# A change to a kernel

A Trainium2 kernel in raw Bass. Each change is traced through the code before it is run; then its result is given, and at the end why.

## The inputs

From the reference program:

~~~python
kernel_name = 'mk_gnn_preln_d4_gnn_r32_743ca8'
~~~

The reference program's inputs, by name, type and shape:

~~~text
x: float32 [625, 512]
src: int32 [20000]
dst: int32 [20000]
edge_type_10: int32 [20000]
edge_weight: float32 [20000]
node_vec1: float32 [625, 1]
L0_gnn_W1: float32 [512, 512]
L0_gnn_b1: float32 [512]
L0_gnn_W2: float32 [512, 512]
L0_gnn_b2: float32 [512]
L1_gnn_W1: float32 [512, 64]
L1_gnn_b1: float32 [64]
L1_gnn_W2: float32 [64, 512]
L1_gnn_b2: float32 [512]
L2_gnn_f_w1: float32 [64, 16]
L2_gnn_f_b1: float32 [16]
L2_gnn_f_w2: float32 [16, 16]
L2_gnn_f_b2: float32 [16]
L2_gnn_s1_w: float32 [4, 16, 512]
L2_gnn_s1_b: float32 [4, 512]
L2_gnn_b1_w: float32 [4, 16, 512]
L2_gnn_b1_b: float32 [4, 512]
L2_gnn_wq: float32 [4, 512, 512]
L2_gnn_bq: float32 [4, 512]
L2_gnn_wk: float32 [4, 512, 512]
L2_gnn_bk: float32 [4, 512]
L2_gnn_wv: float32 [4, 512, 512]
L2_gnn_bv: float32 [4, 512]
L2_gnn_wo: float32 [4, 512, 512]
L2_gnn_bo: float32 [4, 512]
L2_gnn_s2_w: float32 [4, 16, 512]
L2_gnn_s2_b: float32 [4, 512]
L2_gnn_b2_w: float32 [4, 16, 512]
L2_gnn_b2_b: float32 [4, 512]
L2_gnn_m_w1: float32 [4, 512, 512]
L2_gnn_m_b1: float32 [4, 512]
L2_gnn_m_w2: float32 [4, 512, 512]
L2_gnn_m_b2: float32 [4, 512]
L3_gnn_Wq: float32 [2, 512, 512]
L3_gnn_bq: float32 [2, 512]
L3_gnn_Wk: float32 [2, 512, 512]
L3_gnn_bk: float32 [2, 512]
L3_gnn_Wv: float32 [2, 512, 512]
L3_gnn_bv: float32 [2, 512]
L3_gnn_Ws: float32 [2, 512, 512]
L3_gnn_bs: float32 [2, 512]
L3_gnn_W1: float32 [512, 1024]
L3_gnn_b1: float32 [1024]
L3_gnn_W2: float32 [1024, 512]
L3_gnn_b2: float32 [512]
L3_gnn_ln_g: float32 [512]
L3_gnn_ln_b: float32 [512]
~~~

## The kernel

This version passes the check below. Parts that the changes do not touch are left out, as marked.

~~~python
from contextlib import ExitStack
import concourse.bass as bass
import numpy as np
from concourse import mybir
FP32, F32R = mybir.dt.float32, mybir.dt.float32r
BF16, FP16, I32 = mybir.dt.bfloat16, mybir.dt.float16, mybir.dt.int32
ALU = mybir.AluOpType
ACT = mybir.ActivationFunctionType
N, D, E = 625, 512, 20000
TILES, R = 5, 125
C = D // 128
H2 = 314
W = 2 * H2
# ... lines 14 to 25 left out
ET = E // R
CHUNKS = 5
CT = ET // CHUNKS
PACK = 4096.0
ROUND = 1.5 * 2 ** 23
class Jobs:
    def __init__(self, ring, names, times=1):
# ... lines 33 to 35 left out
        self.before = list(counts)
        self.uses = [sum(i % SLOTS == s for i in range(len(names))) for s in range(SLOTS)]
        counts[:] = [b + times * n for b, n in zip(counts, self.uses)]
    def count(self, name, it):
        s, k = self.at[name]
        return it * self.uses[s] + (self.before[s] + k)
    def wait_filled(self, eng, name, it=0):
        s = self.at[name][0]
        eng.wait_ge(self.filled[s], self.count(name, it) + 1)
        return s
    def wait_drained(self, eng, name, it=0):
        eng.wait_ge(self.drained[self.at[name][0]], self.count(name, it) + 1)
    def acquire(self, eng, name, it=0):
        n = self.count(name, it)
        if not isinstance(n, int) or n > 0:
            eng.wait_ge(self.drained[self.at[name][0]], n)
        return self.at[name][0]
class Steps:
    def __init__(self, sem, per_body=0):
        self.sem, self.per_body, self.n, self.it = sem, per_body, 0, 0
# ... lines 56 to 58 left out
    def done(self, ins):
        ins.then_inc(self.sem, 1)
        self.n += 1
    def wait(self, eng):
        eng.wait_ge(self.sem, self.it * self.per_body + self.n)
# ... lines 64 to 83 left out
def build(nc, a, out):
    sizes = dict(res=10240, mask=12576, w0=16384, w1=16384, w2=16384, yt=20480, qk=20096, v=20480,
                 p=12576, pt=25120, ot=20096, ws=8192, cond=2528, rows=6144, small=4096)
# ... lines 87 to 91 left out
    def sb(name, region, shape, dtype=FP32, skip=0):
        return nc.alloc_sbuf_tensor_at(name, shape, dtype, offset=at[region] + skip, align_bytes=16)
# ... lines 94 to 103 left out
    def wide(s, p0=0, p1=128):
        return ps[s][p0:p1, :].rearrange("p (a b) -> p a b", a=2)[:, :, 0:H2]
# ... lines 106 to 134 left out
    vtmp = sb("vtmp", "ot", [R, 2, D])
# ... lines 136 to 142 left out
    pt = pair("pt", "pt", [R, TILES, W])
    ot = pair("ot", "ot", [128, C, W])
    rows = [sb(f"row{n}", "rows", [R, D], FP32, n * D * 4) for n in range(3)]
    cond = sb("cond", "cond", [128, W], F32R)
    ws_raw = sb("ws_raw", "ws", [128, 2, D])
    ws = sb("ws", "ws", [128, 2, D], F32R, 2 * D * 4)
    def sem(name):
        return nc.alloc_semaphore(name)
# ... lines 151 to 153 left out
    def own(eng):
        eng.sem_inc(s_own, 1)
# ... lines 156 to 165 left out
    def pe_wide(pe, jobs, name, it, lhs, rhs, count, m=128, ready=None, parts=(0, 1)):
        s = jobs.acquire(pe, name, it) if 0 in parts else jobs.at[name][0]
        for half in parts:
            ins = matmul3(pe, ps[s][0:m, 512 * half:512 * half + H2], lhs,
                          lambda j, kk: rhs(j, kk)[:, H2 * half:H2 * half + H2], count, None if half else ready)
# ... lines 171 to 178 left out
            ins = pe.transpose(ps[s][0:rows_out, 128 * b:128 * b + rows_in], source(b),
                               ident[0:rows_in, 0:rows_in])
        ins.then_inc(jobs.filled[s], 1)
    def t_slice(t):
        return slice(t * R, (t + 1) * R)
    def proj(weights, act):
        return (lambda c: (lambda i, kk: weights[i][:, kk, c * 128:(c + 1) * 128])), (lambda j, kk: act[j][:, kk, :])
    def split_weights(pool, steps, slot, split_sem, pieces=range(C), cols=D):
        for kk in pieces:
            own(pool)
            steps.done(pool.tensor_scalar(w[slot][0][:, kk, 0:cols], w_raw[slot][:, kk, 0:cols], 1.0, 1.0,
                                          ALU.mult, ALU.mult))
            steps.wait(pool)
            pool.tensor_tensor(w[slot][1][:, kk, 0:cols], w_raw[slot][:, kk, 0:cols],
                               w[slot][0][:, kk, 0:cols].bitcast(FP32), ALU.subtract).then_inc(split_sem, 1)
    def dve_stats(dve, steps, t, source, stats_done):
        steps.done(dve.bn_stats(stats[:, t, :], source))
        steps.wait(dve)
        own(dve)
        dve.bn_aggr(mv[:, t, :], stats[:, t, :]).then_inc(stats_done, 1)
    def pool_rstd(pool, steps, t, rstd_done):
        own(pool)
        steps.done(pool.tensor_scalar(rstd[:, t:t + 1], mv[:, t, 1:2], EPS, 1.0, ALU.add, ALU.mult))
        steps.wait(pool)
        steps.done(pool.tensor_tensor(rstd[:, t:t + 1], rstd[:, t:t + 1], neg_half[:, :], ALU.pow))
        steps.wait(pool)
        own(pool)
        pool.tensor_scalar(nmr[:, t:t + 1], mv[:, t, 0:1], rstd[:, t:t + 1], -1.0, ALU.mult,
                           ALU.mult).then_inc(rstd_done, 1)
    def act_hi(act, jobs, name, it, out_ap, in_ap, hi_done, bias=0.0):
        jobs.wait_filled(act, name, it)
        act.activation(out_ap, in_ap, ACT.Identity, bias=bias).then_inc(hi_done, 1)
    def pe_scores(pe, jobs, h, t, it, qs, ks, r0, r1):
        pe_wide(pe, jobs, f"s{h}_{t}", it, lambda i, kk: qs[i][r0:r1, t_slice(t)], lambda j, kk: ks[j][r0:r1, :], 1, R)
    def pe_prob_transposes(pe, jobs, u, it, units, scaled):
        pe.wait_ge(scaled, it * units + u + 1)
        pe_transposes(pe, jobs, f"t{u // TILES}_{u % TILES}", it,
                      lambda b: prob[:, u % RING_P, b * R:(b + 1) * R], TILES, R, R)
    def pe_values(pe, jobs, h, c, it):
        for part, tile in ((0, 2), (1, TILES - 1)):
            jobs.wait_drained(pe, f"t{h}_{tile}", it)
            if part == 0:
                own(pe)
            pe_wide(pe, jobs, f"pv{h}", it, lambda i, kk: v[i][:, kk, c * 128:(c + 1) * 128],
                    lambda j, kk: pt[j][:, kk, :], TILES, parts=(part,))
    def dve_scores(dve, jobs, u, it, scale):
        name = f"s{u // TILES}_{u % TILES}"
        s = jobs.wait_filled(dve, name, it)
        o = u % SMALL_RING
        own(dve)
        dve.tensor_tensor_reduce(out=halves(prob[:, u % RING_P, :]), in0=wide(s, 0, R),
                                 in1=halves(mask[:, u % TILES, :]), scale=-scale, scalar=1e20, op0=ALU.add,
                                 op1=ALU.min, accum_out=low[:, o:o + 1]).then_inc(jobs.drained[s], 1)
    def act_exp(act, jobs, u, it, exp_done):
        jobs.wait_drained(act, f"s{u // TILES}_{u % TILES}", it)
        o = u % SMALL_RING
        act.activation(prob[:, u % RING_P, :], prob[:, u % RING_P, :], ACT.Exp, bias=low[:, o:o + 1], scale=-1.0,
                       accum_out=denom[:, o:o + 1]).then_inc(exp_done, 1)
    def dve_inverse(dve, steps, u, it, units, exp_done, rinv_done):
        dve.wait_ge(exp_done, it * units + u + 1)
        o = u % SMALL_RING
        steps.done(dve.tensor_scalar(rinv[:, o:o + 1], denom[:, o:o + 1], 1e-16, None, ALU.add))
        steps.wait(dve)
        dve.reciprocal(rinv[:, o:o + 1], rinv[:, o:o + 1]).then_inc(rinv_done, 1)
    def pool_scale(pool, u, it, units, rinv_done, scaled):
        pool.wait_ge(rinv_done, it * units + u + 1)
        o = u % SMALL_RING
        own(pool)
        pool.tensor_scalar(prob[:, u % RING_P, :], prob[:, u % RING_P, :], rinv[:, o:o + 1], 1.0, ALU.mult,
                           ALU.mult).then_inc(scaled, 1)
    def pt_view(part, t):
        return pt[part][:, :, t_slice(t)]
    cnt = sb("cnt", "p", [R, TILES, W])
    ids = [sb(n, "rows", [R, ET], I32, skip) for n, skip in (("dst_i", 0), ("src_i", 640))]
    dstf = sb("dstf", "rows", [R, ET], FP32, 1280)
    srcf = sb("srcf", "rows", [R, ET], FP32, 1920)
    srcm = sb("srcm", "rows", [R, ET], FP32, 2560)
    srcv = sb("srcv", "rows", [R, ET], FP32, 3200)
    upper = sb("upper", "rows", [R, ET], FP32, 3840)
    node = sb("node", "qk", [R, W], FP16)
# ... lines 259 to 275 stand in the diff
    s_ws0 = [sem(f"l0_w{n}_split") for n in range(3)]
    def column(dst, src):
        return dst, src
    with nc.Block() as block:
        @block.sync
        def _(sp):
            sp.dma_start(ids[0][:], a["dst"].rearrange("(p t) -> p t", t=ET)).then_inc(s_ids, 16)
            sp.dma_start(ids[1][:], a["src"].rearrange("(p t) -> p t", t=ET)).then_inc(s_ids, 16)
            sp.dma_start(x[:], a["x"].rearrange("(t p) f -> p t f", p=R)).then_inc(s_x, 16)
            for n, name in enumerate(("L0_gnn_W1", "L0_gnn_W2")):
                sp.dma_start(w_raw[n][:], a[name].rearrange("(c p) n -> p c n", p=128)).then_inc(s_wl[n], 16)
            with nc.allow_non_contiguous_dma("bias columns"):
                for dst, name, pat in ((b0c, "L0_gnn_b1", 1), (bq2, "L2_gnn_bq", 2), (bk2, "L2_gnn_bk", 2),
                                       (bm2, "L2_gnn_m_b1", 2), (bq3, "L3_gnn_bq", 2), (bk3, "L3_gnn_bk", 2),
                                       (bs3, "L3_gnn_bs", 2), (b1c3, "L3_gnn_b1", 1)):
                    src = a[name] if pat == 1 else a[name].rearrange("b n -> (b n)")
                    sp.dma_start(dst[:], src.rearrange("(c p) -> p c", p=128)).then_inc(s_small, 16)
            sp.wait_ge(s_small, 8 * 16)
        @block.gpsimd
        def _(pool):
            steps = Steps(s_pa)
            pool.iota(node[:], [[1, W]], base=0, channel_multiplier=0,
                      allow_small_or_imprecise_dtypes=True).then_inc(s_node, 1)
            steps.done(pool.memset(ident[:], 0.0))
            steps.done(pool.memset(cnt[:], 0.0))
            steps.wait(pool)
            steps.done(pool.affine_select(out=ident[:], in_=ident[:], compare_op=ALU.not_equal, fill=1.0, base=0,
                                          pattern=[[-1, 128]], channel_multiplier=1))
            steps.done(pool.memset(neg_half[:], -0.5))
            steps.wait(pool)
            for m in range(TILES):
                block_m = cnt[:, m, t_slice(m)]
                pool.tensor_tensor(block_m, block_m, ident[0:R, 0:R], ALU.add).then_inc(s_zero, 1)
# ... lines 309 to 329 stand in the diff
            dve.wait_ge(s_ids, 32)
            dve.tensor_copy(dstf[:], ids[0][:]).then_inc(s_idf, 1)
            steps.done(dve.tensor_copy(srcf[:], ids[1][:]))
            steps.wait(dve)
            steps.done(dve.tensor_scalar(upper[:], srcf[:], float(H2), None, ALU.is_ge))
            steps.wait(dve)
            dve.tensor_scalar(srcv[:], upper[:], PACK - 1, 1.0, ALU.mult, ALU.add).then_inc(s_idf, 1)
            dve.scalar_tensor_tensor(out=srcm[:], in0=upper[:], scalar=-float(H2), in1=srcf[:], op0=ALU.mult,
                                     op1=ALU.add).then_inc(s_idf, 1)
            dve.wait_ge(s_idf, 3)
            dve.wait_ge(s_node, 1)
            def onehots(tile, o, first):
                if not first:
                    dve.wait_ge(s_ohu, tile - OH + 1)
                dve.tensor_scalar(oh_d[:, o, :], node[:], dstf[:, bass.ds(tile, 1)], None,
# ... lines 345 to 374 stand in the diff
                    for t in range(TILES):
# ... lines 376 to 382 stand in the diff
            for t in range(TILES):
                act.wait_ge(s_rs, t + 1)
                act.activation(res[:, t, :], x[:, t, :], ACT.Relu, bias=nmr[:, t:t + 1],
# ... lines 386 to 391 stand in the diff
                pe.wait_ge(s_oh, 2 * tile + 2)
                for m in range(TILES):
                    ins = pe.matmul(bank((c * TILES + m) % 8), oh_d[:, o, t_slice(m)], oh_s[:, o, :], start=start,
                                    stop=stop)
                ins.then_inc(s_ohu, 1)
# ... lines 397 to 403 stand in the diff
                    for o in range(OH):
                        edge_tile(c, j * OH + (c * CT + o), o, False, False)
                for o in range(OH):
                    ins = edge_tile(c, c * CT + CT - OH + o, o, False, o == OH - 1)
                pe.wait_ge(s_ohu, (c + 1) * CT)
                pe.sem_inc(s_cf, 1)
    bi = pair("bi", "pt", [R, TILES, W])
    ai_hi = sb("ai_hi", "ot", [R, TILES, W], F32R)
    ai_lo = sb("ai_lo", "ot", [R, 3, W], F32R, TILES * W * 4)
    ai_lo2 = sb("ai_lo2", "v", [R, 2, W], F32R, TILES * D * 4)
    def ai(part, t):
        return ai_hi[:, t, :] if part == 0 else ai_lo[:, t, :] if t < 3 else ai_lo2[:, t - 3, :]
    agg = pair("agg", "qk", [128, C, W])
    ft = pair("ft", "yt", [128, C, W])
    rtmp = sb("rtmp", "rows", [128, 2, W])
    b2row = sb("b2row", "cond", [R, D])
    ht1 = pair("ht1", "qk", [128, C, W])
    r_sum = sb("r_sum", "pt", [R, TILES, HID], FP32, 8 * W * 4)
    r_nat = pair("r_nat", "yt", [R, TILES, 128])
    r_act = sb("r_act", "yt", [R, TILES, HID], FP32, 2 * TILES * 128 * 4)
    b1row = sb("b1row", "yt", [R, HID], FP32, 2 * TILES * 128 * 4 + TILES * HID * 4)
    gt = pair("gt", "rows", [128, W])
    MASKS_AFTER_G, MASKS_AFTER_F = ((0, 1), (2, 3), (4,), (5, 6)), ((7,), (8,), (9,), ())
    W2COL = 4 * HID
    w_l1 = [t[:].rearrange("p c n -> p (c n)") for t in (w_raw[2], w[2][0], w[2][1])]
    scratch = sb("scratch", "v", [R, W], FP32, TILES * D * 4 + 2 * W * 4)
    one_row = sb("one_row", "v", [1, D], FP32, TILES * D * 4 + 3 * W * 4)
    noise = sb("noise", "pt", [64, W])
    phase = sb("phase", "pt", [64, W], FP32, W * 4)
    turns = sb("turns", "pt", [64, W], I32, 2 * W * 4)
    angle = sb("angle", "pt", [64, W], FP32, 3 * W * 4)
    emb = sb("emb", "pt", [64, W], FP32, 4 * W * 4)
    pre = sb("pre", "pt", [COND, W], FP32, 5 * W * 4)
    sig = sb("sig", "pt", [COND, W], FP32, 6 * W * 4)
    cond_hi = sb("cond_hi", "pt", [128, W], F32R, 7 * W * 4)
    CONST = 8 * W * 4 + TILES * HID * 4
    act1 = sb("act1", "pt", [32, W], FP32, CONST)
    f_w1 = sb("f_w1", "pt", [64, COND], FP32, CONST + W * 4)
    f_w2 = sb("f_w2", "pt", [COND + 1, 128], FP32, CONST + W * 4 + 64)
    f_b1 = sb("f_b1", "pt", [COND, 1], FP32, CONST + W * 4 + 592)
    freq = sb("freq", "pt", [64, 1], FP32, CONST + W * 4 + 624)
    quarter = sb("quarter", "pt", [64, 1], FP32, CONST + W * 4 + 656)
    shift = sb("shift", "pt", [64, 1], FP32, CONST + W * 4 + 688)
    TWO_PI_HIGH = 6.28125
    TWO_PI_LOW = 2 * np.pi - TWO_PI_HIGH
    names = [f"b{t}" for t in range(TILES)] + [f"g{c}" for c in range(C)] + [f"f{c}" for c in range(C)]
    tail = ["o0", "o1", "c1", "o2", "o3", "y0", "o4", "y1", "r", "y2", "y3", "y4", "c2", "ga"]
    names += tail
    names += [f"p{t}" for t in range(TILES)]
    ring = ([sem(f"slot{s}_filled") for s in range(SLOTS)], [sem(f"slot{s}_drained") for s in range(SLOTS)], [0] * SLOTS)
    jobs = Jobs(ring, names)
    s_hi, s_ai, s_relu, s_fd = sem("g_hi"), sem("g_ai_split"), sem("g_relu"), sem("g_f_split")
    s_row, s_xb, s_st, s_rs, s_hn = sem("g_rows"), sem("g_bias_added"), sem("g_stats"), sem("g_rstd"), sem("g_norm")
    s_pg, s_vg, s_w2, s_r, s_pad, s_w2z = (sem("g_pool_steps"), sem("g_dve_steps"), sem("g_w2_split"),
                                           sem("g_r_split"), sem("g_pads"), sem("g_w2_zeroed"))
    s_r1 = sem("g_b1row")
    s_in, s_k, s_fw, s_sp = sem("c_loaded"), sem("c_constants"), sem("c_f_w2_ready"), sem("spilled")
    s_max, s_ln, s_m = sem("c_clamped"), sem("c_logs"), sem("c_masks")
    s_ang, s_sin, s_ex, s_a1 = sem("c_angle"), sem("c_sin"), sem("c_exp"), sem("c_act1")
    s_c2, s_xs, s_wszero, s_wsz = sem("c_cond_hi"), sem("x_spilled"), sem("ws_zeroed"), sem("ws_constant_rows")
    s_wsl, s_wss, s_rows = sem("ws_loaded"), sem("ws_split"), [sem(f"row{n}_loaded") for n in range(3)]
    s_wl2 = [sem(f"l2_w{n}_loaded") for n in range(3)]
    s_wsp = [sem(f"l2_w{n}_split") for n in range(3)]
    def block_of(name, it):
        ap = a[name][bass.ds(it, 1)] if not isinstance(it, int) else a[name][it:it + 1]
        return ap
    def load_w(sp, n, name, it, loaded):
        sp.dma_start(w_raw[n][:], block_of(name, it).rearrange("a (c p) n -> p (a c) n", p=128)).then_inc(loaded[n], 16)
    def load_ws(sp, which, it):
        for quad in range(4):
            for n, kind in enumerate("sb"):
                sp.dma_start(ws_raw[32 * quad:32 * quad + COND, n, :],
                             block_of(f"L2_gnn_{kind}{which}_w", it).rearrange("a c n -> (a c) n")).then_inc(s_wsl, 16)
                sp.dma_start(ws_raw[32 * quad + COND:32 * quad + COND + 1, n, :],
                             block_of(f"L2_gnn_{kind}{which}_b", it)).then_inc(s_wsl, 16)
    WS_DMAS = 16
    def split_ws(pool, steps):
        own(pool)
        steps.done(pool.tensor_scalar(ws[:], ws_raw[:], 1.0, 1.0, ALU.mult, ALU.mult))
        for n, quad in enumerate((1, 3)):
            steps.wait(pool)
            rows_q = slice(32 * quad, 32 * quad + 32)
            steps.done(pool.tensor_tensor(ws[rows_q], ws_raw[rows_q], ws[rows_q].bitcast(FP32), ALU.subtract))
        steps.wait(pool)
# ... lines 488 to 490 left out
    with nc.Block() as block:
        @block.sync
        def _(sp):
# ... lines 494 to 521 left out
            sp.dma_start(mask_spill, cnt[:]).then_inc(s_sp, 16)
# ... lines 523 to 529 left out
        def _(pool):
            steps = Steps(s_pg)
            steps.done(pool.memset(one_row[:], 1.0))
            steps.wait(pool)
# ... lines 534 to 538 left out
            for t in range(TILES):
                steps.done(pool.tensor_scalar(ai(0, t), cnt[:, t, :], 1.0, 1.0, ALU.mult, ALU.mult))
                steps.wait(pool)
                pool.tensor_tensor(ai(1, t), cnt[:, t, :], ai(0, t).bitcast(FP32),
                                   ALU.subtract).then_inc(s_ai, 1)
            pool.wait_ge(s_row, 16)
            for t in range(TILES):
                pool.tensor_tensor(x[:, t, :], x[:, t, :], b2row[:], ALU.add).then_inc(s_xb, 1)
            pool.wait_ge(s_wl[2], 48)
            steps.done(pool.tensor_scalar(w_l1[1][:, 0:W2COL + D], w_l1[0][:, 0:W2COL + D], 1.0, 1.0, ALU.mult,
                                          ALU.mult))
            steps.wait(pool)
# ... lines 551 to 559 left out
            for quad in range(2):
                part = slice(32 * quad, 32 * quad + 32)
                steps.done(pool.iota(freq[part, :], [[0, 1]], base=1, channel_multiplier=1,
                                     allow_small_or_imprecise_dtypes=True))
                steps.done(pool.memset(quarter[part, :], 0.25 * quad))
                steps.done(pool.memset(shift[part, :], float(np.pi / 2) * quad))
                steps.wait(pool)
            pool.memset(noise[:, N:W], 0.0).then_inc(s_k, 1)
            pool.tensor_scalar(freq[:], freq[:], float(np.float32(2 * np.pi / 16)), 1.0, ALU.mult,
                               ALU.mult).then_inc(s_k, 1)
# ... lines 570 to 581 left out
            for part in yt:
                steps.done(pool.memset(part[:, :, N:W].bitcast(FP32), 0.0))
# ... lines 584 to 588 left out
            for part in pt:
                steps.done(pool.memset(part[:, :, N:W].bitcast(FP32), 0.0))
            steps.wait(pool)
        @block.scalar
        def _(act):
# ... lines 594 to 597 left out
            for t in range(TILES):
                s = jobs.wait_filled(act, f"b{t}")
                act.activation(mask[:, t, 0:N].rearrange("p (a b) -> p a b", a=TILES), blocks(s, TILES, R),
                               ACT.Copy).then_inc(s_hn, 1)
                act.activation(bi[0][:, t, 0:N].rearrange("p (a b) -> p a b", a=TILES), blocks(s, TILES, R),
                               ACT.Copy).then_inc(s_hi, 1)
# ... lines 604 to 631 left out
            act.activation(halves(cond[0:64, :]), wide(s, 0, 64), ACT.Copy).then_inc(s_c2, 1)
            act.activation(halves(cond_hi[64:128, :]), wide(s, 64, 128), ACT.Copy).then_inc(s_c2, 1)
# ... lines 634 to 640 left out
        def _(dve):
# ... lines 642 to 649 left out
            def make_mask(n):
                counts, over, t = (mask, SCALE2, n) if n < TILES else (cnt, SCALE3, n - TILES)
# ... lines 652 to 656 left out
                steps.done(dve.tensor_tensor(diagonal, diagonal, ident[0:R, 0:R], ALU.subtract))
                steps.wait(dve)
# ... lines 659 to 662 left out
                steps.done(dve.tensor_scalar(counts[:, t, :], counts[:, t, :], 0.0, NOEDGE, ALU.is_equal, ALU.mult))
                steps.wait(dve)
                dve.wait_ge(s_ln, n + 1)
                dve.scalar_tensor_tensor(out=counts[:, t, :], in0=scratch[:], scalar=over, in1=counts[:, t, :],
                                         op0=ALU.mult, op1=ALU.add).then_inc(s_m, 1)
            def embed_noise():
                dve.wait_ge(s_in, 48)
                dve.wait_ge(s_k, 4)
                steps.done(dve.tensor_scalar(phase[:], noise[:], freq[:, 0:1], None, ALU.mult))
                steps.wait(dve)
                steps.done(dve.tensor_scalar(turns[:], phase[:], float(1 / (2 * np.pi)), quarter[:, 0:1], ALU.mult,
                                             ALU.add))
                steps.wait(dve)
                steps.done(dve.scalar_tensor_tensor(out=angle[:], in0=turns[:], scalar=-TWO_PI_HIGH, in1=phase[:],
                                                    op0=ALU.mult, op1=ALU.add))
                steps.wait(dve)
                steps.done(dve.scalar_tensor_tensor(out=phase[:], in0=turns[:], scalar=-TWO_PI_LOW, in1=angle[:],
                                                    op0=ALU.mult, op1=ALU.add))
                steps.wait(dve)
                steps.done(dve.tensor_scalar(angle[:], phase[:], shift[:, 0:1], 3.14159, ALU.add, ALU.min))
                steps.wait(dve)
                dve.tensor_scalar(phase[:], angle[:], -3.14159, None, ALU.max).then_inc(s_ang, 1)
            def act_one():
                dve.wait_ge(s_ex, 1)
                steps.done(dve.tensor_scalar(sig[:], sig[:], 1.0, None, ALU.add))
                steps.wait(dve)
                steps.done(dve.reciprocal(sig[:], sig[:]))
                steps.wait(dve)
                dve.tensor_tensor(act1[0:COND, :], pre[:], sig[:], ALU.mult).then_inc(s_a1, 1)
# ... lines 692 to 699 left out
            for c in range(C):
                jobs.wait_drained(dve, f"f{c}")
                steps.done(dve.tensor_copy(ft[0][:, c, :], rtmp[:, c % 2, :]))
                steps.wait(dve)
# ... lines 704 to 709 left out
            def residual(name, t):
                s = jobs.wait_filled(dve, name)
                dve.tensor_tensor(x[:, t, :], ps[s][0:R, 0:D], x[:, t, :], ALU.add).then_inc(jobs.drained[s], 1)
# ... lines 713 to 727 left out
            dve.tensor_tensor(r_sum[:], ps[s][0:R, 0:TILES * HID].rearrange("p (a b) -> p a b", a=TILES),
                              b1row[:].rearrange("p (a b) -> p a b", a=1).to_broadcast([R, TILES, HID]),
                              ALU.add).then_inc(jobs.drained[s], 1)
            jobs.wait_drained(dve, "r")
            steps.done(dve.tensor_scalar(r_act[:], r_sum[:], 0.0, None, ALU.max))
            steps.wait(dve)
            steps.done(dve.tensor_copy(r_nat[0][:, :, 0:HID], r_act[:]))
            steps.wait(dve)
# ... lines 736 to 740 left out
            dve.tensor_tensor(halves(cond[64:128, :]), wide(s, 64, 128), halves(cond_hi[64:128, :].bitcast(FP32)),
# ... lines 742 to 747 left out
        def _(pe):
            for t in range(TILES):
                pe_transposes(pe, jobs, f"b{t}", 0, lambda b: cnt[:, b, t_slice(t)], TILES, R, R)
# ... lines 751 to 758 left out
            def condition(name):
                s = jobs.acquire(pe, name)
                for half in range(2):
                    cols = slice(half * H2, half * H2 + H2)
                    if name == "c1":
                        ins = pe.matmul(ps[s][0:COND, 512 * half:512 * half + H2], f_w1[:], emb[:, cols], start=True,
                                        stop=True)
                    else:
                        ins = pe.matmul(ps[s][:, 512 * half:512 * half + H2], f_w2[:], act1[0:COND + 1, cols],
# ... lines 768 to 821 left out
    def body(eng, run, last_differs):
        n = BLOCKS - 1 if last_differs else BLOCKS
        with eng.Fori(0, n) as it:
# ... lines 825 to 827 left out
    with nc.Block() as block:
# ... lines 829 to 860 left out
        def _(pool):
            steps = Steps(s_pm, POOL_STEPS)
            def run(it, more):
                steps.body(it)
                def add_row(n, t):
                    pool.wait_ge(s_hn, it * 2 * TILES + TILES)
                    pool.wait_ge(s_rows[n], it * 16 + 16)
                    pool.tensor_tensor(res[:, t, :], res[:, t, :], rows[n][:], ALU.add).then_inc(s_xb, 1)
# ... lines 869 to 898 left out
        def modulate(dve, steps, it, name, t, norm_index):
# ... lines 900 to 903 left out
            steps.done(dve.tensor_tensor(y1[:], xn[:, t % 2, :], ps[s][0:R, 0:D], ALU.mult))
            steps.wait(dve)
            dve.tensor_tensor(y2[:, t % 2, :], y1[:], ps[s][0:R, D:2 * D], ALU.add).then_inc(jobs.drained[s], 1)
        @block.vector
        def _(dve):
# ... lines 909 to 912 left out
            def run(it, more):
# ... lines 914 to 924 left out
                for name in before_p:
# ... lines 926 to 935 left out
                    elif kind == "v":
# ... lines 937 to 941 left out
                        dve.tensor_tensor(vtmp[:, t % 2, :], ps[s][0:R, 0:D], rows[0][:], ALU.add).then_inc(jobs.drained[s], 1)
# ... lines 943 to 946 left out
                    elif kind in "qk":
# ... lines 948 to 950 left out
                        dve.scalar_tensor_tensor(out=halves(buf[h % 2][1][:]), in0=wide(s),
                                                 scalar=bias[:, bass.ds(it * C + h, 1)],
                                                 in1=halves(buf[h % 2][0][:]).bitcast(FP32), op0=ALU.add,
# ... lines 954 to 964 left out
                    elif kind == "p":
                        h = int(name[2])
                        s = wait_hi(name)
                        dve.tensor_tensor(halves(ot[1][:, h, :]), wide(s), halves(ot[0][:, h, :]).bitcast(FP32),
# ... lines 969 to 973 left out
                for c in range(C):
# ... lines 975 to 977 left out
                    for t in range(c, TILES, C):
                        dve.wait_ge(s_hn, it * 2 * TILES + 2 * TILES)
                        dve.wait_ge(s_rows[2], it * 16 + 16)
                        dve.tensor_tensor(res[:, t, :], res[:, t, :], rows[2][:], ALU.add).then_inc(s_xb2, 1)
                    jobs.wait_drained(dve, f"f{c}", it)
                    steps.done(dve.tensor_copy(ht[0][:, c, :], ftmp[:, c % 2, :]))
                    steps.wait(dve)
# ... lines 985 to 994 left out
            def residual(dve, steps, it, name, t):
                s = jobs.wait_filled(dve, name, it)
                dve.tensor_tensor(res[:, t, :], ps[s][0:R, 0:D], res[:, t, :], ALU.add).then_inc(jobs.drained[s], 1)
# ... lines 998 to 1001 left out
        def _(act):
            def run(it, more):
                for name in before_p:
# ... lines 1005 to 1016 left out
                    elif kind == "v":
# ... lines 1018 to 1020 left out
                        act.activation(v[0][:, t, :], vtmp[:, t % 2, :], ACT.Copy).then_inc(s_vh, 1)
# ... lines 1022 to 1029 left out
                    elif kind == "p":
                        act_hi(act, jobs, name, it, halves(ot[0][:, int(name[2]), :]), wide(s), s_hi)
                for c in range(C):
                    act.wait_ge(s_wl2[2], it * 32 + 32)
                    act.activation(w[2][0][:, c, :], w_raw[2][:, c, :], ACT.Copy).then_inc(s_w2h, 1)
# ... lines 1035 to 1041 left out
        def _(pe):
            def weights_ready(n, it, which):
                pe.wait_ge(s_wsp[n], it * 2 * C + which * C)
            def run(it, more):
                lhs_q, rhs_y = proj(w[1], yt)
                lhs_k, _ = proj(w[2], yt)
                for name in names:
                    kind = name[0]
                    if kind == "n":
# ... lines 1051 to 1053 left out
                        for n in range(2):
                            ins = pe.matmul(ps[s][0:R, D * n:D * n + D], cond[:, t_slice(t)], ws[:, n, :], start=True,
# ... lines 1056 to 1086 left out
                    elif kind == "o":
# ... lines 1088 to 1090 left out
                        pe_natural(pe, jobs, name, it, lambda i, kk: ot[i][:, kk, t_slice(t)],
# ... lines 1092 to 1113 left out
    enc = sb("enc", "ot", [128, C, W])
    acc = sb("acc", "ot", [128, C, W], FP32, C * W * 4)
# ... lines 1116 to 1124 left out
    with nc.Block() as block:
# ... lines 1126 to 1145 left out
        def _(dve):
            steps = Steps(s_ve_)
            dve.wait_ge(s_x, 16)
            for t in range(TILES):
                dve.tensor_tensor(x[:, t, :], x[:, t, :], res[:, t, :], ALU.add).then_inc(s_sum, 1)
# ... lines 1151 to 1158 left out
        def _(act):
# ... lines 1160 to 1163 left out
            for t in range(TILES):
                s = jobs.wait_filled(act, f"a{t}")
                act.activation(enc[:, :, t_slice(t)], blocks(s, C), ACT.Copy).then_inc(s_enc, 1)
                act.activation(yt[0][:, :, t_slice(t)], blocks(s, C), ACT.Copy).then_inc(s_hi, 1)
# ... lines 1168 to 1184 left out
    def layers(eng, run):
        with eng.Fori(0, LAYERS - 1) as it:
            run(it, True)
        run(LAYERS - 1, False)
    def layers_alike(eng, run):
        with eng.Fori(0, LAYERS) as it:
# ... lines 1191 to 1193 left out
    with nc.Block() as block:
# ... lines 1195 to 1239 left out
        def _(dve):
            steps = Steps(s_vt, UNITS3)
            dve.sem_inc(s_xt, 1)
            def run(it):
# ... lines 1244 to 1258 left out
                for name in names:
# ... lines 1260 to 1262 left out
                    if kind == "v":
# ... lines 1264 to 1268 left out
                        dve.tensor_tensor(xn[:, t % 2, :], ps[s][0:R, 0:D], rows[0][:], ALU.add).then_inc(jobs.drained[s], 1)
# ... lines 1270 to 1273 left out
                    elif kind in "qk":
# ... lines 1275 to 1277 left out
                        dve.scalar_tensor_tensor(out=halves(buf[c % 2][1][:]), in0=wide(s),
                                                 scalar=bias[:, bass.ds(it * C + c, 1)],
                                                 in1=halves(buf[c % 2][0][:]).bitcast(FP32), op0=ALU.add,
# ... lines 1281 to 1293 left out
                    else:
# ... lines 1295 to 1298 left out
                        before = into_acc[c][:into_acc[c].index(name)]
                        if before:
                            jobs.wait_drained(dve, before[-1], it)
                        if kind == "w":
                            dve.scalar_tensor_tensor(out=halves(acc[:, c, :]), in0=wide(s),
                                                     scalar=bs3[:, bass.ds(it * C + c, 1)], in1=halves(acc[:, c, :]),
                                                     op0=ALU.add, op1=ALU.add).then_inc(jobs.drained[s], 1)
                        else:
                            dve.tensor_tensor(halves(acc[p0:p1, c, :]), wide(s, p0, p1), halves(acc[p0:p1, c, :]),
                                              ALU.add).then_inc(jobs.drained[s], 1)
# ... lines 1309 to 1315 left out
        def _(act):
            def run(it):
                act.wait_ge(s_xt, it * C + 1)
                for c in range(C):
                    act.activation(acc[:, c, :], enc[:, c, :], ACT.Copy).then_inc(s_acc, 1)
                for name in names:
                    kind = name[0]
                    s = jobs.at[name][0]
                    if kind == "v":
                        t = int(name[1])
                        jobs.wait_drained(act, name, it)
                        act.activation(v[0][:, t, :], xn[:, t % 2, :], ACT.Copy).then_inc(s_vh, 1)
# ... lines 1328 to 1335 left out
                for c in range(C):
# ... lines 1337 to 1339 left out
                    act.activation(yt[0][:, c, :], acc[:, c, :], ACT.Copy).then_inc(s_xh, 1)
# ... lines 1341 to 1377 left out
    z = sb("z", "pt", [R, TILES, D])
    nrm = sb("nrm", "pt", [R, TILES, D], FP32, TILES * D * 4)
# ... lines 1380 to 1395 left out
    with nc.Block() as block:
# ... lines 1397 to 1409 left out
        def _(pool):
# ... lines 1411 to 1416 left out
            for t in range(TILES):
                pool.tensor_tensor(xo[:, t, :], xo[:, t, :], res[:, t, :], ALU.add).then_inc(s_xs, 1)
                jobs.wait_filled(pool, f"a{t}")
                pool.tensor_tensor(nrm[:, t, :], nrm[:, t, :], rows[0][:], ALU.add).then_inc(s_nb, 1)
# ... lines 1421 to 1426 left out
        def _(dve):
            steps = Steps(s_vd_)
            def affine(t, n, out_ap):
# ... lines 1430 to 1432 left out
                steps.done(dve.tensor_tensor(y1[:], xn[:, t % 2, :], rows[1][:], ALU.mult))
                steps.wait(dve)
                dve.tensor_tensor(out_ap, y1[:], rows[2][:], ALU.add).then_inc(s_n, 1)
# ... lines 1436 to 1445 left out
            for c in range(2 * C):
                jobs.wait_drained(dve, f"f{c}")
                steps.done(dve.tensor_copy(ut[0][:, c, :], ftmp[:, c % 2, :]))
                steps.wait(dve)
# ... lines 1450 to 1452 left out
            def result(t):
                affine(t, 1, y2[:, t % 2, :])
                dve.wait_ge(s_n, TILES + t + 1)
                dve.tensor_tensor(xo[:, t, :], y2[:, t % 2, :], xo[:, t, :], ALU.add).then_inc(s_o, 1)
            for t in range(TILES):
                s = jobs.wait_filled(dve, f"p{t}")
                dve.tensor_tensor(z[:, t, :], ps[s][0:R, 0:D], nrm[:, t, :], ALU.add).then_inc(jobs.drained[s], 1)
# ... lines 1460 to 1469 left out
        def _(act):
            for t in range(TILES):
                s = jobs.wait_filled(act, f"n{t}")
                act.activation(z[:, t, :], ps[s][0:R, 0:D], ACT.Copy).then_inc(jobs.drained[s], 1)
# ... lines 1474 to 1538 left out
~~~

## The check

Each version is built for the chip and then run in the instruction-level simulator with its race detector on. The run must end, and the outputs must be finite and agree with the reference within bounds. A version can fail by a data race, a semaphore race, a deadlock, NaN or inf, wrong values, a read of memory that it has not written, or a refusal by the build. The simulator fills memory that was never written with NaN and refuses most reads of bytes that still belong to an earlier tile. The race detector takes semaphore waits and drains, with what follows from them, as order. Queue order serves between TensorE's matmuls and transposes, except in the row-tile case below; on another engine it does not order a compute instruction's write after an earlier compute instruction's read, whatever the distance. It also counts as data races, when nothing orders them, two engines on one PSUM bank and 32-partition quadrant, reads included; two matmuls from different row tiles of one tiling mode into one bank and quadrant; and two Pool instructions in which different Q7 cores both read or both write the same 16 partitions, the cores being counted from each operand's start partition. A wait on an engine's compute instruction covers its earlier compute instructions. Most reads of SBUF or PSUM bytes last written under another tensor's name are refused, padding included.

## Change 1, to the kernel above

~~~diff
--- before.py
+++ after.py
@@ -259,17 +259,27 @@
     OH = 4
     oh_d = sb("oh_d", "qk", [R, OH, W], BF16, 1280)
     oh_s = sb("oh_s", "qk", [R, OH, H2], BF16, 1280 + OH * W * 2)
-    above = sb("above", "ws", [R, 2, H2])
-    below = sb("below", "ws", [R, 2, H2], FP32, 2 * H2 * 4)
-    quotient = sb("quotient", "cond", [R, H2])
+    words = sb("words", "pt", [R, TILES, H2])
+    quotient = sb("quotient", "pt", [R, TILES, H2], FP32, TILES * H2 * 4)
+    above = sb("above", "pt", [R, TILES, H2], FP32, 2 * TILES * H2 * 4)
+    below = sb("below", "pt", [R, TILES, H2], FP32, 3 * TILES * H2 * 4)
     h_pair = pair("h", "yt", [R, TILES, D])
+    def unpack_above(eng, c, m):
+        n = c * TILES + m
+        eng.wait_ge(s_words, n + 1)
+        if c > 0:
+            eng.wait_ge(s_added, 2 * (n - TILES) + 2)
+        eng.tensor_scalar(quotient[:, m, :], words[:, m, :], -2001.0, 1 / PACK, ALU.add, ALU.mult).then_inc(s_quot, 1)
+        eng.wait_ge(s_quot, n + 1)
+        eng.tensor_scalar(above[:, m, :], quotient[:, m, :], ROUND, -ROUND, ALU.add, ALU.add).then_inc(s_above, 1)
     def bank(n, cols=H2):
         return ps[n // 2][0:R, 512 * (n % 2):512 * (n % 2) + cols]
     s_ids, s_x, s_node, s_idf = sem("ids_loaded"), sem("x_loaded"), sem("node_made"), sem("ids_ready")
     s_wl = [sem(f"w{n}_loaded") for n in range(3)]
     s_small = sem("columns_loaded")
     s_oh, s_ohu = sem("onehots_ready"), sem("onehots_used")
-    s_cf, s_unp = sem("counts_filled"), sem("counts_unpacked")
+    s_cf, s_words = sem("counts_filled"), sem("counts_moved")
+    s_quot, s_above, s_below = sem("quotients"), sem("counts_above"), sem("counts_below")
     s_added, s_zero = sem("counts_added"), sem("counts_set")
     s_st, s_rs, s_hn, s_hh, s_hl = sem("a_stats"), sem("a_rstd"), sem("a_norm"), sem("a_hhi"), sem("a_hlo")
     s_pa, s_va = sem("a_pool_steps"), sem("a_dve_steps")
@@ -309,21 +319,26 @@
             def add(c):
                 for m in range(TILES):
                     n = c * TILES + m
-                    pool.wait_ge(s_unp, 2 * n + 2)
-                    pool.wait_ge(s_zero if n < TILES else s_added, TILES if n < TILES else 2 * (n - TILES) + 2)
-                    pool.tensor_tensor(cnt[:, m, 0:H2], cnt[:, m, 0:H2], below[:, n % 2, :],
-                                       ALU.add).then_inc(s_added, 1)
-                    pool.tensor_tensor(cnt[:, m, H2:W], cnt[:, m, H2:W], above[:, n % 2, :],
-                                       ALU.add).then_inc(s_added, 1)
+                    before = (s_zero, TILES) if c == 0 else (s_added, 2 * (n - TILES) + 2)
+                    pool.wait_ge(*before)
+                    pool.wait_ge(s_above, n + 1)
+                    if c < CHUNKS - 1:
+                        pool.wait_ge(s_below, n + 1)
+                        pool.tensor_tensor(cnt[:, m, 0:H2], cnt[:, m, 0:H2], below[:, m, :],
+                                           ALU.add).then_inc(s_added, 1)
+                    pool.tensor_tensor(cnt[:, m, H2:W], cnt[:, m, H2:W], above[:, m, :],
+                                       ALU.add).then_inc(s_added if c < CHUNKS - 1 else s_zero, 1)
             for t in range(TILES):
                 pool.wait_ge(s_st, t + 1)
                 pool_rstd(pool, steps, t, s_rs)
             for c in range(CHUNKS):
+                if c < CHUNKS - 1:
+                    for m in range(TILES):
+                        unpack_above(pool, c, m)
                 add(c)
                 if c < 2:
                     pool.wait_ge(s_wl[c], 16)
                     split_weights(pool, steps, c, s_ws0[c])
-            pool.wait_ge(s_added, 2 * CHUNKS * TILES)
         @block.vector
         def _(dve):
             steps = Steps(s_va)
@@ -345,30 +360,28 @@
                                   ALU.is_equal).then_inc(s_oh, 1)
                 dve.tensor_scalar(oh_s[:, o, :], node[:, 0:H2], srcm[:, bass.ds(tile, 1)],
                                   srcv[:, bass.ds(tile, 1)], ALU.is_equal, ALU.mult).then_inc(s_oh, 1)
-            def unpack(c):
-                for m in range(TILES):
+            def unpack_below(c, tiles):
+                for m in tiles:
                     n = c * TILES + m
-                    b = n % 8
-                    dve.wait_ge(s_cf, c + 1)
-                    if n >= 2:
-                        dve.wait_ge(s_added, 2 * (n - 2) + 2)
-                    steps.done(dve.tensor_scalar(quotient[:], bank(b), -2001.0, 1 / PACK, ALU.add, ALU.mult))
-                    steps.wait(dve)
-                    dve.tensor_scalar(above[:, n % 2, :], quotient[:], ROUND, -ROUND, ALU.add,
-                                      ALU.add).then_inc(s_unp, 1)
-                    dve.wait_ge(s_unp, 2 * n + 1)
-                    dve.scalar_tensor_tensor(out=below[:, n % 2, :], in0=above[:, n % 2, :], scalar=-PACK,
-                                             in1=bank(b), op0=ALU.mult, op1=ALU.add).then_inc(s_unp, 1)
+                    dve.wait_ge(s_above, n + 1)
+                    if c > 0:
+                        dve.wait_ge(s_added, 2 * (n - TILES) + 2)
+                    dve.scalar_tensor_tensor(out=below[:, m, :], in0=above[:, m, :], scalar=-PACK,
+                                             in1=words[:, m, :], op0=ALU.mult, op1=ALU.add).then_inc(s_below, 1)
             for c in range(CHUNKS):
                 for o in range(OH):
                     onehots(c * CT + o, o, c == 0)
-                if c > 0:
-                    unpack(c - 1)
-                else:
+                if c == 0:
                     dve.wait_ge(s_x, 16)
                     for t in range(TILES):
                         dve_stats(dve, steps, t, x[:, t, :], s_st)
-                with dve.Fori(1, CT // OH) as j:
+                else:
+                    unpack_below(c - 1, (0, 1))
+                for o in range(OH):
+                    onehots(c * CT + OH + o, o, False)
+                if c > 0:
+                    unpack_below(c - 1, (2, 3, 4))
+                with dve.Fori(2, CT // OH) as j:
                     for o in range(OH):
                         onehots(j * OH + (c * CT + o), o, False)
                 if c == 1:
@@ -376,7 +389,11 @@
                         dve.wait_ge(s_hh, t + 1)
                         dve.tensor_tensor(h_pair[1][:, t, :], res[:, t, :], h_pair[0][:, t, :].bitcast(FP32),
                                           ALU.subtract).then_inc(s_hl, 1)
-            unpack(CHUNKS - 1)
+            for m in range(TILES):
+                unpack_above(dve, CHUNKS - 1, m)
+                unpack_below(CHUNKS - 1, (m,))
+                dve.wait_ge(s_below, (CHUNKS - 1) * TILES + m + 1)
+                dve.tensor_tensor(cnt[:, m, 0:H2], cnt[:, m, 0:H2], below[:, m, :], ALU.add).then_inc(s_added, 1)
         @block.scalar
         def _(act):
             act.wait_ge(s_x, 16)
@@ -386,6 +403,13 @@
                                scale=rstd[:, t:t + 1]).then_inc(s_hn, 1)
                 act.wait_ge(s_hn, t + 1)
                 act.activation(h_pair[0][:, t, :], res[:, t, :], ACT.Copy).then_inc(s_hh, 1)
+            for c in range(CHUNKS):
+                act.wait_ge(s_cf, c + 1)
+                for m in range(TILES):
+                    n = c * TILES + m
+                    if c > 0:
+                        act.wait_ge(s_below, n - TILES + 1)
+                    act.activation(words[:, m, :], bank(n % 8), ACT.Copy).then_inc(s_words, 1)
         @block.tensor
         def _(pe):
             def edge_tile(c, tile, o, start, stop):
@@ -397,7 +421,7 @@
                 return ins
             for c in range(CHUNKS):
                 if c > 0:
-                    pe.wait_ge(s_unp, 2 * min(c * TILES, max(0, (c + 1) * TILES - 8)))
+                    pe.wait_ge(s_words, (c + 1) * TILES - 8)
                 for o in range(OH):
                     edge_tile(c, c * CT + o, o, o == 0, False)
                 with pe.Fori(1, CT // OH - 1) as j:
~~~

### Trace

1. The diff in order.
 - Buffers: `words`, `quotient`, `above`, `below` become [125, 5, 314] fp32 in region `pt`; they leave `ws` and `cond`. `unpack_above(eng, c, m)` is new and waits on `s_words` and `s_added`.
 - Semaphores: `s_unp` gives way to `s_words`, `s_quot`, `s_above`, `s_below`.
 - Pool: `add(c)` is rewritten. In chunk 4 it adds only the upper half and increments `s_zero`. `unpack_above` runs on Pool for chunks 0 to 3. The closing wait on `s_added` goes.
 - DVE: `unpack_below` runs in the next chunk, a second group of one-hots is peeled, and `Fori` starts at 2. The tail runs `unpack_above`, `unpack_below` and a `cnt` add that increments `s_added`.
 - ACT: copies banks into `words`.
 - PE: the bank-reuse wait moves to `s_words`.

2. Space. One tensor is 5·314·4 = 6280 bytes; four are 25120, and `pt=25120`. Offsets 0, 6280, 12560 and 18840 end exactly at the limit. The later tenants of `pt` belong to later blocks. This closes.

3. Operand legality. Pool now reads `words`, which is SBUF; only ACT reads `bank(n % 8)`, and ACT may read PSUM. DVE's `unpack_below` has two SBUF inputs, both starting at partition 0. Every new buffer is written before its read: ACT writes `words`, then `quotient`, `above` and `below` follow, each behind its semaphore. Closed.

4. Trip counts. ET = 160, CT = 32, OH = 4. DVE makes two peeled groups plus j = 2..7, so 8 groups. PE does one group, then j = 1..6, then the last: also 8. The second peeled group's tiles are c·32+4+o, with `first` False, so it waits for tile−3 uses. This agrees with PE's order.

5. Banks. Does PE overwrite a bank before ACT has read it? At c = 1, n = 5..9 uses banks 5, 6, 7, 0, 1; banks 0 and 1 held n = 0, 1, and the wait is `s_words` ≥ 2. At c = 2, banks 2..6 held n = 2..6, and the wait is 7. At c = 4, n = 20..24 reuses the banks of n = 12..16, and the wait is 17. Each fits. ACT reading n = 2..4 while PE writes banks 5, 6, 7, 0, 1 touches other banks, as the Trainium skill's PSUM page demands. Chunk completion is `s_cf`, raised after `pe.wait_ge(s_ohu, (c + 1) * CT)`, a wait on matmul completions.

6. Deadlock. Chunk 1 on DVE waits for `s_above` 1; that needs ACT's word 0, which needs `s_cf` 1, which needs only chunk 0's one-hots. ACT first passes `s_rs`, which Pool raises from DVE's statistics in chunk 0. Pool's add(0) waits for `s_below`, which DVE supplies in chunk 1. PE's chunk 1 waits for `s_words` 2, independent of that. No cycle.

7. Reuse of `words`. ACT at n waits for `s_below` ≥ n−4, meaning DVE has finished below for n−5. That read came after `s_above` n−4, which Pool raised after its own quotient read. Closed.

8. Reuse of `above` and `below` in the middle. Pool at c = 2, m = 1 (n = 11) waits for `s_added` ≥ 2·6+2 = 14. Only Pool has incremented it so far, two per tile, so 14 means the adds of n = 0..6 have finished. DVE waits for the same value. Closed for chunks 0 to 3.

9. Shared counts in the tail. `s_quot` and `s_above` take 20 increments from Pool, then 5 from DVE. DVE waited for `s_above` ≥ 20 in `unpack_below(3, (2, 3, 4))`, before its own first increment; Pool's quotients precede that. Those two are ordered.

10. The same question for `s_added`. Pool brings it to 40 with add(0) to add(3); DVE's tail adds 5 more. Are Pool's 40 known to DVE before its first? At m = 0, n = 20, the wait is 2·15+2 = 32, which covers Pool's adds up to n = 15 only. DVE then writes quotient, above and below for m = 0, waits only for that 32 again and on its own `s_quot`, `s_above`, `s_below`, and issues
 `dve.tensor_tensor(cnt[:, m, 0:H2], ...).then_inc(s_added, 1)`.
 Pool's increments 33 to 40 need not have happened yet.

11. At m = 1 the wait is `s_added` ≥ 34. It can be met by Pool's 34, or by Pool's 33 plus DVE's 1. At m = 2 the wait of 36 can be met by Pool's 34 plus 2; at m = 4, 40 by 36 plus 4. So different increments meet one wait. The consequences are real: Pool's 34th is the add that reads `above[:, 1, :]` for n = 16, and DVE overwrites that tile after the wait. At m = 2, Pool's 35th writes `cnt[:, 2, 0:H2]`, which DVE also updates.

12. Does another chain order Pool's add(3) before DVE's tail? After add(3) Pool runs add(4) at once, whose increments go to `s_zero`; DVE never waits for that. PE's chunk 4 waits for `s_words` and `s_oh`; ACT's chunk 4 waits for `s_below` and `s_cf`. None depends on add(3). In time, add(3) runs beside DVE's chunk 4 one-hots and would usually be long finished, but no wait says so. Pool's own chunk 4 waits, 32+2m, have the same mixture: DVE's increments can stand in for Pool's.

13. The removed closing wait. Pool ended by waiting for `s_added` 50; now the total is 45, so the wait had to go. How the block end orders the engines is not printed; other printed engine programs also end on plain increments. No verdict rests on it.

14. Values. Chunk 4's lower half is added by DVE and the upper by Pool, each once; `above`, `below` and the packing constants are unchanged. Arithmetic gives no fault.

15. Weighing. Space, banks, trips and progress close. The one open place is `s_added` with two unordered incrementers in the tail. A detector looking at who can satisfy a wait meets it whatever the timing. The data race behind it arises only through the same ambiguous wait. The forecast is a semaphore race, with a pass left possible if the detector goes only by the order actually run.

Verdict before the run: it fails with a semaphore race (chance of passing: 30 in 100).

### Result

The version was refused by the build.

~~~text
AssertionError: SBUF tensor quotient_120 offset=168392 not aligned to 16
  line 1560, in kernel: program(nc, {n: (list(v.shape), v.dtype) for n, v in arrays.items()})
  line 1554, in program: build(nc, a, out)
  line 263, in build: quotient = sb("quotient", "pt", [R, TILES, H2], FP32, TILES * H2 * 4)
  line 93, in sb: return nc.alloc_sbuf_tensor_at(name, shape, dtype, offset=at[region] + skip, align_bytes=16)
~~~

## Trying a fix

The message says that `quotient` would start at byte 168392, which is not a multiple of the 16 that `sb` asks for through `align_bytes=16`. Its skip is `TILES * H2 * 4` = 5·314·4 = 6280, and 6280 = 392·16 + 8. The region base is 168392 − 6280 = 162112, a multiple of 16, so the skip alone is at fault. The change's new placement line set it off. `below`, at three times the skip, has the same slip; `above`, at 12560, is aligned. Step 2 checked only the total. Rounding each slot to 6288 bytes would end `below` at 3·6288 + 6280 = 25144, past `pt=25120`. A repair must supply aligned starts and room. Three buffers at a 6288-byte pitch fit in `pt`, ending at 18856; `below` fits at offset 0 of `ws`, which has 8192 bytes and which the change vacated.

~~~diff
--- before.py
+++ after.py
@@ -261,7 +261,7 @@
     oh_s = sb("oh_s", "qk", [R, OH, H2], BF16, 1280 + OH * W * 2)
     words = sb("words", "pt", [R, TILES, H2])
-    quotient = sb("quotient", "pt", [R, TILES, H2], FP32, TILES * H2 * 4)
-    above = sb("above", "pt", [R, TILES, H2], FP32, 2 * TILES * H2 * 4)
-    below = sb("below", "pt", [R, TILES, H2], FP32, 3 * TILES * H2 * 4)
+    quotient = sb("quotient", "pt", [R, TILES, H2], FP32, TILES * H2 * 4 + 8)
+    above = sb("above", "pt", [R, TILES, H2], FP32, 2 * (TILES * H2 * 4 + 8))
+    below = sb("below", "ws", [R, TILES, H2])
     h_pair = pair("h", "yt", [R, TILES, D])
     def unpack_above(eng, c, m):
~~~

The starts become 0, 6288 and 12576 in `pt` and 0 in `ws`, all aligned and inside their regions, so the build should go past this assertion. No printed program of the first block uses `ws` otherwise. The ordering is unchanged, so the fault that steps 10 to 12 describe is still there: `s_added` takes DVE increments beside Pool's unordered 33 to 40. That semaphore race will probably show now, which weighs heavily against a pass. Chance of passing: 14 in 100.

The patched version failed with a semaphore race.

~~~text
SemaphoreRace: DVE (I-998) increments semaphore 116:counts_added from 40 to 41 and is not ordered after Pool (I-431)'s wait for it >= 34, which can be met by Pool (I-410) (incremented it to 33), Pool (I-411) (incremented it to 34) and also by Pool (I-410) (incremented it to 33) and this update: on hardware the wait may pass after either.
~~~

### A second try, on top of the first

The alignment fault is gone, and the fault of steps 10 to 12, which it hid, now shows. Semaphore 116, `counts_added`, is `s_added`. Pool's wait for 34 is the one at n = 16 or 21, 2·(21 − 5) + 2 = 34 being the one in `add(4)` at m = 1. The message names Pool's increments to 33 and 34 as meeting it, or the one to 33 plus DVE's update, seen going from 40 to 41. DVE's last cover before that update is 32. The change's tail line with `then_inc(s_added, 1)` set it off. A repair must leave `s_added` to Pool alone, so that 32 + 2m always means that `add(3)` has finished tile m. No printed wait needs DVE's five increments. Moving them to DVE's own step count cures Pool's and DVE's waits together, whereas a wait for 40 would delay the tail.

~~~diff
--- before.py
+++ after.py
@@ -394,5 +394,5 @@
                 unpack_below(CHUNKS - 1, (m,))
                 dve.wait_ge(s_below, (CHUNKS - 1) * TILES + m + 1)
-                dve.tensor_tensor(cnt[:, m, 0:H2], cnt[:, m, 0:H2], below[:, m, :], ALU.add).then_inc(s_added, 1)
+                steps.done(dve.tensor_tensor(cnt[:, m, 0:H2], cnt[:, m, 0:H2], below[:, m, :], ALU.add))
         @block.scalar
         def _(act):
~~~

Only Pool raises `s_added` now, to 40, and the largest wait is 2·19 + 2 = 40, so nothing starves. DVE's wait of 32 + 2m covers Pool's reads of `above` and `below` and both its `cnt` writes for tile m. DVE's increments of `s_quot` and `s_above` follow its wait for `s_above` 20, hence the counted ones. The remaining risk is the block end without Pool's closing wait, or a left-out wait; both look small. Chance of passing: 85 in 100.

The patched version passed the check.

The pass confirms both repairs for the check; the patched version was not run on a chip. It cures both faults and gives up only the placement of `below` in `pt`. The second cause has three slips. The wait at "n = 16 or 21" is n = 21 alone: at n = 16 it is for 24. "must leave" is too strong: a wait for 40 before DVE's first add would also order them. That it "would delay the tail" was not measured.

## Why change 1 failed

The helper `sb` passes `align_bytes=16`, and the assertion holds each byte offset to it. Before the change `above` started its region, `below` had the skip 2·314·4 = 2512 = 157·16, and `quotient` started its region too.

The second fault has its own rule. For a wait for at least a count, an increment that the wait did not count is safe if it is ordered after the wait or after the increments that the wait counted. DVE's tail increment of `s_added` was ordered after neither. Before the change Pool alone raised `s_added`.

On a chip. The build refuses this version, so no program exists and nothing reaches a chip.

The trace in hindsight. Step 2 went wrong. It wrote "Offsets 0, 6280, 12560 and 18840 end exactly at the limit" and closed on the space total, without dividing the offsets by the 16 that the printed helper asks for. Step 15 repeated the error: it listed space as closed and called `s_added` "the one open place", so the forecast named a semaphore race where the build refused first.

Steps 10 and 11 had found the second fault, and the run after the first patch bears them out. The mixture of Pool's 33 with DVE's first increment is step 11's; the wait that the checker named is Pool's, of the kind given at the end of step 12. Step 13's total of 45 is right for the failing version. It becomes 40 in the patched version, all of it from Pool.

To carry over. When a change packs several tensors into one region by byte offsets, divide every offset by the alignment that the allocation helper asks for, as well as adding up the total. A refusal by the build can hide a race, so keep the trace's other open points in view after it.
